# A change to a kernel

A Trainium2 kernel in Tile for eight cores. Each change is traced through the code before it is run; then its result is given, and at the end why.

## The inputs

From the reference program:

~~~python
kernel_name = 'mk_flamingo_gated_d2_seqx_r4_ef8174'
~~~

The reference program's inputs, by name, type and shape, before any split over the cores:

~~~text
x: bfloat16 [16, 112, 256]
ctx_1024: bfloat16 [16, 375, 256]
g_xattn: bfloat16 [2]
g_ffn: bfloat16 [2]
L0_xattn_ln_gamma: bfloat16 [256]
L0_xattn_ln_beta: bfloat16 [256]
L0_xattn_w_q: bfloat16 [256, 1024]
L0_xattn_w_kv: bfloat16 [256, 2048]
L0_xattn_w_out: bfloat16 [1024, 256]
L0_xattn_b_out: bfloat16 [256]
L0_xattn_gate: bfloat16 [1]
L0_ffn_w_freq_real: bfloat16 [256, 256]
L0_ffn_w_freq_imag: bfloat16 [256, 256]
L0_ffn_bias: bfloat16 [256]
L1_xattn_Wq: bfloat16 [256, 256]
L1_xattn_bq: bfloat16 [256]
L1_xattn_Wk: bfloat16 [256, 256]
L1_xattn_bk: bfloat16 [256]
L1_xattn_Wv: bfloat16 [256, 256]
L1_xattn_bv: bfloat16 [256]
L1_ffn_scale: bfloat16 [256]
L1_ffn_gate_w: bfloat16 [16, 256]
L1_ffn_gate_b: bfloat16 [16]
L1_ffn_mlp1_w: bfloat16 [16, 512, 256]
L1_ffn_mlp1_b: bfloat16 [16, 512]
L1_ffn_mlp2_w: bfloat16 [16, 256, 256]
L1_ffn_mlp2_b: bfloat16 [16, 256]
~~~

## The kernel

This version passes the check below.

~~~python
import ml_dtypes
import numpy as np
import concourse.bass as bass
from concourse import mybir
CORES = ("core_a", "core_b", "hbm")
BF = mybir.dt.bfloat16
F32 = mybir.dt.float32
FH = mybir.dt.float16
ALU = mybir.AluOpType
ACT = mybir.ActivationFunctionType
NB = 2
S = 112
D = 256
SK = 375
KC = 125
NC3 = 3
NH = 16
E = 16
EPS = 1e-5
def input_shard_spec():
    return {"x": (CORES, None, None), "ctx_1024": (CORES, None, None)}
def _dft_constants():
    n = np.arange(D)
    ang = 2 * np.pi * ((n[:, None] * n[None, :]) % D) / D
    c, s = np.cos(ang), np.sin(ang)
    return np.stack([c, s, -s], axis=1).astype(np.float16)
def kernel(tc, ins, outs):
    nc = tc.nc
    out = outs[0]
    V, SC, PL, PE, SP = nc.vector, nc.scalar, nc.gpsimd, nc.tensor, nc.sync
    dft_d = nc.inline_tensor(_dft_constants(), name="dft_consts")
    ident_d = nc.inline_tensor(np.eye(128).astype(ml_dtypes.bfloat16), name="ident_const")
    with (
        tc.sbuf_pool(name="cst", bufs=1) as cst,
        tc.sbuf_pool(name="wk", bufs=2) as wk,
        tc.psum_pool(name="psum", bufs=5) as psp,
        tc.psum_pool(name="psc", bufs=2) as psc,
        tc.psum_pool(name="psy", bufs=1) as psy,
    ):
        def ps(shape, dt=F32):
            return psp.tile(shape, dt, name="ps", tag="ps")
        def pc(shape, dt=F32):
            return psc.tile(shape, dt, name="pc", tag="pc")
        def ct(shape, dt, name):
            return cst.tile(shape, dt, name=name)
        def colvec(eng, name, dram):
            t = ct([128, 2], BF, name)
            with nc.allow_non_contiguous_dma(reason="small per-partition vector"):
                eng.dma_start(out=t[:], in_=dram[:].rearrange("(k p) -> p k", p=128))
            return t
        def bcast(eng, name, dram, n, parts):
            t = ct([parts, n], BF, name)
            eng.dma_start(out=t[:], in_=dram[:].unsqueeze(0).to_broadcast([parts, n]))
            return t
        ident = ct([128, 128], BF, "ident")
        ctx = ct([KC, NB * NC3, D], BF, "ctx")
        x = ct([S, NB, D], BF, "x")
        wq = ct([128, 2, 1024], BF, "wq")
        wkv = ct([128, 2, 2048], BF, "wkv")
        wout = ct([128, 8, D], BF, "wout")
        SC.dma_start(out=x[:], in_=ins["x"][:, :, :].rearrange("b p d -> p b d"))
        SP.dma_start(out=ident[:], in_=ident_d[:, :])
        SP.dma_start(out=ctx[:], in_=ins["ctx_1024"][:, :, :].rearrange("b (c p) d -> p (b c) d", p=KC))
        gamma = colvec(PL, "gamma", ins["L0_xattn_ln_gamma"])
        beta = colvec(PL, "beta", ins["L0_xattn_ln_beta"])
        SC.dma_start(out=wq[:], in_=ins["L0_xattn_w_q"][:, :].rearrange("(k p) n -> p k n", p=128))
        wkv_d = ins["L0_xattn_w_kv"][:, :].rearrange("(k p) n -> p k n", p=128)
        SP.dma_start(out=wkv[:, :, 0:512], in_=wkv_d[:, :, 0:512])
        SP.dma_start(out=wkv[:, :, 1024:1536], in_=wkv_d[:, :, 1024:1536])
        SP.dma_start(out=wkv[:, :, 512:1024], in_=wkv_d[:, :, 512:1024])
        SP.dma_start(out=wkv[:, :, 1536:2048], in_=wkv_d[:, :, 1536:2048])
        gx = bcast(SC, "gx", ins["g_xattn"], 2, 128)
        gf = bcast(SC, "gf", ins["g_ffn"], 2, 128)
        gt = bcast(SC, "gt", ins["L0_xattn_gate"], 1, 128)
        identh = ct([128, 128], FH, "identh")
        V.tensor_copy(out=identh[:], in_=ident[:])
        nhalf = ct([128, 2], F32, "nhalf")
        V.memset(nhalf[:], -0.5)
        qbd = ct([128, NB, 8, 2, S], FH, "qbd")
        V.memset(qbd[:], 0.0)
        v = ct([KC, NB, NC3, NH, 65], BF, "v")
        V.memset(v[:, :, :, :, 64:65], 1.0)
        v1 = ct([KC, NB, NC3, 257], BF, "v1")
        V.memset(v1[:, :, :, 256:257], 1.0)
        th = ct([128, 5], F32, "th")
        SC.activation(out=th[:, 0:2], in_=gx[:], func=ACT.Tanh)
        SC.activation(out=th[:, 2:4], in_=gf[:], func=ACT.Tanh)
        SC.activation(out=th[:, 4:5], in_=gt[:], func=ACT.Tanh)
        def stats(src):
            st = wk.tile([S, 6], F32, name="bnst")
            V.bn_stats(out=st[:], in_=src)
            mv = wk.tile([S, 2], F32, name="bnmv", bufs=4)
            V.bn_aggr(out=mv[:], in_=st[:])
            return mv
        def rsqrt(src):
            n = src.shape[-1]
            r = wk.tile([S, 2], F32, name="rstd", bufs=4)
            PL.tensor_tensor(out=r[:, 0:n], in0=src, in1=nhalf[0:S, 0:n], op=ALU.pow)
            return r
        def affine(src, a, b):
            t = wk.tile([S, 1], F32, name="veps", bufs=4)
            V.tensor_scalar(out=t[:], in0=src, scalar1=a, scalar2=b, op0=ALU.mult, op1=ALU.add)
            return t
        def normalize(dst, src, mv, r):
            V.tensor_scalar(out=dst, in0=src, scalar1=mv[:, 0:1], scalar2=r, op0=ALU.subtract, op1=ALU.mult)
        def transpose2(src, evac):
            p = pc([128, 2, S], FH)
            for kk in range(2):
                PE.transpose(out=p[:, kk, :], in_=src[:, kk * 128:(kk + 1) * 128], identity=identh[0:S, 0:S])
            evac(p)
        xnT = ct([128, 2, NB, S], FH, "xnT")
        for b in range(NB):
            mv = stats(x[:, b, :])
            ve = affine(mv[:, 1:2], 1.0 + EPS, EPS * EPS)
            r = rsqrt(ve[:])
            xn = wk.tile([S, D], FH, name="xn")
            normalize(xn[:], x[:, b, :], mv, r[:, 0:1])
            def ev(p, b=b):
                for kk in range(2):
                    V.tensor_scalar(out=xnT[:, kk, b, :], in0=p[:, kk, :], scalar1=gamma[:, kk:kk + 1],
                                    scalar2=beta[:, kk:kk + 1], op0=ALU.mult, op1=ALU.add)
            transpose2(xn, ev)
        ctxT = ct([128, 2, NB, SK], BF, "ctxT")
        for b in range(NB):
            for kk in range(2):
                p = ps([128, NC3, 128], BF)
                for c in range(NC3):
                    PE.transpose(out=p[:, c, 0:KC], in_=ctx[:, b * NC3 + c, kk * 128:(kk + 1) * 128],
                                 identity=ident[0:KC, 0:KC])
                cp = V.tensor_copy if kk else SC.copy
                cp(out=ctxT[:, kk, b, :].rearrange("p (c n) -> p c n", c=NC3), in_=p[:, :, 0:KC])
        for o2 in range(4):
            p = ps([128, 2, NB, S])
            for oo in range(2):
                oc = o2 * 2 + oo
                for kk in range(2):
                    PE.matmul(out=p[:, oo, :, :], lhsT=wq[:, kk, oc * 128:(oc + 1) * 128], rhs=xnT[:, kk, :, :],
                              start=kk == 0, stop=kk == 1)
            for hf in range(2):
                rows = slice(hf * 64, hf * 64 + 64)
                cp = V.tensor_copy if hf else SC.copy
                cp(out=qbd[rows, :, o2 * 2:o2 * 2 + 2, hf, :].rearrange("p b o s -> p o b s"), in_=p[rows, :, :, :])
        SP.dma_start(out=wout[:], in_=ins["L0_xattn_w_out"][:, :].rearrange("(k p) n -> p k n", p=128))
        bout = bcast(SP, "bout", ins["L0_xattn_b_out"], D, S)
        dft = ct([128, 2, 3, D], FH, "dft")
        wre = ct([128, 2, D], BF, "wre")
        wim = ct([128, 2, D], BF, "wim")
        SP.dma_start(out=dft[:], in_=dft_d[:, :, :].rearrange("(k p) t n -> p k t n", p=128))
        SP.dma_start(out=wre[:], in_=ins["L0_ffn_w_freq_real"][:, :].rearrange("(k p) n -> p k n", p=128))
        SP.dma_start(out=wim[:], in_=ins["L0_ffn_w_freq_imag"][:, :].rearrange("(k p) n -> p k n", p=128))
        l1wv = ct([128, 2, D], BF, "l1wv")
        SP.dma_start(out=l1wv[:], in_=ins["L1_xattn_Wv"][:, :].rearrange("(k p) n -> p k n", p=128))
        fbias = bcast(PL, "fbias", ins["L0_ffn_bias"], D, S)
        bq = colvec(PL, "bq", ins["L1_xattn_bq"])
        bv = bcast(PL, "bv", ins["L1_xattn_bv"], D, S)
        rsc = colvec(SP, "rsc", ins["L1_ffn_scale"])
        gw = ct([E, D], BF, "gw")
        SP.dma_start(out=gw[:], in_=ins["L1_ffn_gate_w"][:, :])
        b1 = ct([E, 512], BF, "b1")
        SP.dma_start(out=b1[:], in_=ins["L1_ffn_mlp1_b"][:, :])
        gbias = bcast(SP, "gbias", ins["L1_ffn_gate_b"], E, S)
        b2 = ct([128, D], BF, "b2")
        V.memset(b2[:], 0.0)
        SP.dma_start(out=b2[0:E, :], in_=ins["L1_ffn_mlp2_b"][:, :])
        l1wqT = ct([128, 2, D], BF, "l1wqT")
        SP.dma_start_transpose(out=l1wqT[:], in_=ins["L1_xattn_Wq"][:, :])
        l1wkT = ct([128, 2, D], BF, "l1wkT")
        SP.dma_start_transpose(out=l1wkT[:], in_=ins["L1_xattn_Wk"][:, :])
        EG = 4
        w1T, w2T = [], []
        w1d = ins["L1_ffn_mlp1_w"][:, :, :].rearrange("e i h -> (e i) h")
        w2d = ins["L1_ffn_mlp2_w"][:, :, :].rearrange("e h i -> (e h) i")
        for g in range(E // EG):
            t1 = ct([128, 2, EG * 512], BF, f"w1T{g}")
            SP.dma_start_transpose(out=t1[:], in_=w1d[g * EG * 512:(g + 1) * EG * 512, :])
            t2 = ct([128, 2, EG * 256], BF, f"w2T{g}")
            SP.dma_start_transpose(out=t2[:], in_=w2d[g * EG * 256:(g + 1) * EG * 256, :])
            w1T.append(t1)
            w2T.append(t2)
        c0 = ct([128, 1], F32, "c0")
        PL.tensor_tensor(out=c0[:], in0=th[:, 0:1], in1=th[:, 4:5], op=ALU.mult)
        c1, c2, c3 = th[:, 2:3], th[:, 1:2], th[:, 3:4]
        def scaled(name, src, c):
            t = ct([S, D], F32, name)
            PL.tensor_scalar(out=t[:], in0=src[:], scalar1=c[0:S, :], scalar2=None, op0=ALU.mult)
            return t
        bout_s = scaled("bout_s", bout, c0)
        xb0 = []
        for b in range(NB):
            t = ct([S, D], F32, f"xb0_{b}")
            PL.tensor_tensor(out=t[:], in0=x[:, b, :], in1=bout_s[:], op=ALU.add)
            xb0.append(t)
        fb_s = scaled("fb_s", fbias, c1)
        bv_s = scaled("bv_s", bv, c2)
        kT = ct([128, NB, 8, SK], FH, "kT")
        x1s, x1fs = [None] * NB, [None] * NB
        def attention(b):
            pT = wk.tile([KC, 8 * NC3 * 2 * S + 16], BF, name="pT", tag=f"pT{b}", bufs=1)
            V.memset(pT[:, 8 * NC3 * 2 * S:], 0.0)
            att = wk.tile([S, NH, 64], FH, name="att")
            def kproj(oc):
                p = ps([128, SK])
                for kk in range(2):
                    PE.matmul(out=p[:], lhsT=wkv[:, kk, oc * 128:(oc + 1) * 128], rhs=ctxT[:, kk, b, :],
                              start=kk == 0, stop=kk == 1)
                V.tensor_copy(out=kT[:, b, oc, :], in_=p[:])
            def vproj(i):
                hf, c = divmod(i, NC3)
                p = ps([KC, 8, 64])
                for kk in range(2):
                    PE.matmul(out=p[:], lhsT=ctxT[:, kk, b, c * KC:(c + 1) * KC],
                              rhs=wkv[:, kk, 1024 + hf * 512:1024 + (hf + 1) * 512], start=kk == 0, stop=kk == 1)
                cp = V.tensor_copy if i % 2 else SC.copy
                cp(out=v[:, b, c, hf * 8:hf * 8 + 8, 0:64], in_=p[:])
            def scores(u):
                p = ps([KC, 2, 2 * S])
                for t in range(2):
                    pr, c = divmod(u * 2 + t, NC3)
                    PE.matmul(out=p[:, t, :], lhsT=kT[:, b, pr, c * KC:(c + 1) * KC], rhs=qbd[:, b, pr, :, :],
                              start=True, stop=True)
                SC.activation(out=pT[:, u * 4 * S:(u + 1) * 4 * S], in_=p[:].rearrange("p a s -> p (a s)"),
                              func=ACT.Exp, scale=0.125)
            def values(g):
                p = ps([128, 4, 65])
                for hh in range(4):
                    h = g * 4 + hh
                    for c in range(NC3):
                        off = ((h // 2) * NC3 + c) * 2 * S + (h % 2) * S
                        PE.matmul(out=p[:, hh, :], lhsT=pT[:, off:off + 128], rhs=v[:, b, c, h, :],
                                  start=c == 0, stop=c == 2)
                rc = wk.tile([S, 4], F32, name="rc")
                V.reciprocal(out=rc[:], in_=p[0:S, :, 64])
                V.tensor_tensor(out=att[:, g * 4:g * 4 + 4, :], in0=p[0:S, :, 0:64],
                                in1=rc[:].unsqueeze(2).to_broadcast([S, 4, 64]), op=ALU.mult)
            kproj(0)
            kproj(1)
            for pr2 in range(4):
                for u in range(pr2 * 3, pr2 * 3 + 3):
                    scores(u)
                if pr2 < 3:
                    kproj(2 * pr2 + 2)
                    kproj(2 * pr2 + 3)
                if pr2 < 2:
                    for i in range(NC3):
                        vproj(pr2 * NC3 + i)
                if pr2:
                    values(pr2 - 1)
            values(3)
            attT = wk.tile([128, 8, S], FH, name="attT")
            af = att[:].rearrange("p h d -> p (h d)")
            for q in range(2):
                p = ps([128, 4, S], FH)
                for j in range(4):
                    jj = q * 4 + j
                    PE.transpose(out=p[:, j, :], in_=af[:, jj * 128:(jj + 1) * 128], identity=identh[0:S, 0:S])
                V.tensor_copy(out=attT[:, q * 4:q * 4 + 4, :], in_=p[:])
            p = ps([S, D])
            for j in range(8):
                PE.matmul(out=p[:], lhsT=attT[:, j, :], rhs=wout[:, j, :], start=j == 0, stop=j == 7)
            x1 = ct([S, D], F32, f"x1_{b}")
            V.scalar_tensor_tensor(out=x1[:], in0=p[:], scalar=c0[0:S, :], in1=xb0[b][:], op0=ALU.mult, op1=ALU.add)
            x1f = ct([S, D], F32, f"x1f_{b}")
            PL.tensor_tensor(out=x1f[:], in0=x1[:], in1=fb_s[:], op=ALU.add)
            x1s[b], x1fs[b] = x1, x1f
        arT = ct([128, 2, D], FH, "arT")
        aiT = ct([128, 2, D], FH, "aiT")
        mm = ct([128, 2, D], FH, "mm")
        wqk = ct([128, 2, D], FH, "wqk")
        bqk = ct([128, 2], F32, "bqk")
        gwT = ct([128, 2, E], BF, "gwT")
        b1T = ct([128, 4, E], F32, "b1T")
        b1m = ct([128, 4, E], F32, "b1m")
        def spectral_matrix():
            for oc in range(2):
                for dst, t0, t1 in ((arT, (wre, 0), (wim, 1)), (aiT, (wim, 0), (wre, 2))):
                    p = ps([128, D])
                    n = 0
                    for w, t in (t0, t1):
                        for kk in range(2):
                            PE.matmul(out=p[:], lhsT=w[:, kk, oc * 128:(oc + 1) * 128], rhs=dft[:, kk, t, :],
                                      start=n == 0, stop=n == 3)
                            n += 1
                    SC.copy(out=dst[:, oc, :], in_=p[:])
            for nk in range(2):
                p = ps([128, D])
                n = 0
                for a, t in ((arT, 0), (aiT, 2)):
                    for kk in range(2):
                        PE.matmul(out=p[:], lhsT=a[:, kk, nk * 128:(nk + 1) * 128], rhs=dft[:, kk, t, :],
                                  start=n == 0, stop=n == 3)
                        n += 1
                SC.mul(out=mm[:, nk, :], in_=p[:], mul=1.0 / D)
        def score_matrix():
            p = ps([128, 2, D])
            for oc in range(2):
                for kk in range(2):
                    PE.matmul(out=p[:, oc, :], lhsT=l1wqT[:, kk, oc * 128:(oc + 1) * 128], rhs=l1wkT[:, kk, :],
                              start=kk == 0, stop=kk == 1)
            SC.copy(out=wqk[:], in_=p[:])
            p = ps([128, 2])
            for oc in range(2):
                for kk in range(2):
                    PE.matmul(out=p[:, oc:oc + 1], lhsT=l1wkT[:, kk, oc * 128:(oc + 1) * 128], rhs=bq[:, kk:kk + 1],
                              start=kk == 0, stop=kk == 1)
            V.tensor_copy(out=bqk[:], in_=p[:])
        def keys_values(b):
            for c in range(NC3):
                p = ps([KC, D])
                for kk in range(2):
                    PE.matmul(out=p[:], lhsT=ctxT[:, kk, b, c * KC:(c + 1) * KC], rhs=l1wv[:, kk, :],
                              start=kk == 0, stop=kk == 1)
                SC.copy(out=v1[:, b, c, 0:256], in_=p[:])
        def small_transposes():
            p = ps([128, 6, E], BF)
            for kk in range(2):
                PE.transpose(out=p[:, kk, :], in_=gw[:, kk * 128:(kk + 1) * 128], identity=ident[0:E, 0:E])
            b1v = b1[:].rearrange("e (j i t) -> e j t i", j=2, t=2)
            for j in range(2):
                for t in range(2):
                    PE.transpose(out=p[:, 2 + j * 2 + t, :], in_=b1v[:, j, t, :], identity=ident[0:E, 0:E])
            V.tensor_copy(out=gwT[:], in_=p[:, 0:2, :])
            V.tensor_copy(out=b1T[:], in_=p[:, 2:6, :])
            V.tensor_scalar(out=b1m[:], in0=p[:, 2:6, :], scalar1=-7.0, scalar2=None, op0=ALU.add)
        tT = ct([128, 2, NB, S], FH, "tT")
        rT = ct([128, NB, S], BF, "rT")
        gbc = ct([128, NB, E, S], BF, "gbc")
        xrs = [None] * NB
        last_exp = [None] * NB
        last_pool = [None]
        def chain(b):
            mv = stats(x1s[b][:])
            ve = affine(mv[:, 1:2], 1.0, EPS)
            r = rsqrt(ve[:])
            xn = wk.tile([S, D], FH, name="xn")
            normalize(xn[:], x1s[b][:], mv, r[:, 0:1])
            nT = wk.tile([128, 2, S], FH, name="nT")
            transpose2(xn, lambda p: V.tensor_copy(out=nT[:], in_=p[:]))
            p = pc([S, D])
            for kk in range(2):
                PE.matmul(out=p[:], lhsT=nT[:, kk, :], rhs=mm[:, kk, :], start=kk == 0, stop=kk == 1)
            x2 = ct([S, D], F32, f"x2_{b}")
            V.scalar_tensor_tensor(out=x2[:], in0=p[:], scalar=c1[0:S, :], in1=x1fs[b][:], op0=ALU.mult, op1=ALU.add)
            x2v = ct([S, D], F32, f"x2v_{b}")
            PL.tensor_tensor(out=x2v[:], in0=x2[:], in1=bv_s[:], op=ALU.add)
            mv = stats(x2[:])
            ve = affine(mv[:, 1:2], 1.0, EPS)
            r = rsqrt(ve[:])
            xn = wk.tile([S, D], FH, name="xn")
            normalize(xn[:], x2[:], mv, r[:, 0:1])
            nT = wk.tile([128, 2, S], FH, name="nT")
            transpose2(xn, lambda p: V.tensor_copy(out=nT[:], in_=p[:]))
            q1T = wk.tile([128, 2, S], FH, name="q1T")
            p = pc([128, 2, S])
            for oc in range(2):
                for kk in range(2):
                    PE.matmul(out=p[:, oc, :], lhsT=wqk[:, kk, oc * 128:(oc + 1) * 128], rhs=nT[:, kk, :],
                              start=kk == 0, stop=kk == 1)
            for oc in range(2):
                V.tensor_scalar(out=q1T[:, oc, :], in0=p[:, oc, :], scalar1=bqk[:, oc:oc + 1], scalar2=None, op0=ALU.add)
            p = pc([KC, NC3, S])
            for c in range(NC3):
                for kk in range(2):
                    PE.matmul(out=p[:, c, :], lhsT=ctxT[:, kk, b, c * KC:(c + 1) * KC], rhs=q1T[:, kk, :],
                              start=kk == 0, stop=kk == 1)
            p1 = wk.tile([KC, NC3, S], BF, name="p1")
            last_exp[b] = SC.activation(out=p1[:], in_=p[:], func=ACT.Exp, scale=1.0 / 16.0)
            p = pc([S, 257])
            for c in range(NC3):
                PE.matmul(out=p[:], lhsT=p1[:, c, :], rhs=v1[:, b, c, :], start=c == 0, stop=c == 2)
            rc = wk.tile([S, 1], F32, name="rc1")
            V.reciprocal(out=rc[:], in_=p[:, 256:257])
            rc2 = wk.tile([S, 1], F32, name="rc2")
            V.tensor_tensor(out=rc2[:], in0=rc[:], in1=c2[0:S, :], op=ALU.mult)
            x3 = ct([S, D], F32, f"x3_{b}")
            V.scalar_tensor_tensor(out=x3[:], in0=p[:, 0:256], scalar=rc2[:], in1=x2v[:], op0=ALU.mult, op1=ALU.add)
            mv = stats(x3[:])
            ve2 = wk.tile([S, 2], F32, name="ve2")
            V.tensor_scalar(out=ve2[:, 0:1], in0=mv[:, 1:2], scalar1=1.0 + EPS, scalar2=EPS * EPS, op0=ALU.mult, op1=ALU.add)
            V.tensor_scalar(out=ve2[:, 1:2], in0=mv[:, 1:2], scalar1=1.0, scalar2=EPS, op0=ALU.mult, op1=ALU.add)
            r = rsqrt(ve2[:])
            xn = wk.tile([S, D], FH, name="xn")
            normalize(xn[:], x3[:], mv, r[:, 0:1])
            def ev(p):
                for kk in range(2):
                    V.tensor_scalar(out=tT[:, kk, b, :], in0=p[:, kk, :], scalar1=rsc[:, kk:kk + 1], scalar2=None, op0=ALU.mult)
            transpose2(xn, ev)
            p = pc([S, E])
            for kk in range(2):
                PE.matmul(out=p[:], lhsT=tT[:, kk, b, :], rhs=gwT[:, kk, :], start=kk == 0, stop=kk == 1)
            g = wk.tile([S, E], F32, name="glog")
            V.tensor_tensor(out=g[:], in0=p[:], in1=gbias[:], op=ALU.add)
            m8 = wk.tile([S, 8], F32, name="m8")
            V.max(out=m8[:], in_=g[:])
            gm = wk.tile([S, E], F32, name="gm")
            V.tensor_scalar(out=gm[:], in0=g[:], scalar1=m8[:, 0:1], scalar2=None, op0=ALU.subtract)
            ge = wk.tile([S, E], F32, name="ge")
            V.tensor_scalar(out=ge[:], in0=g[:], scalar1=m8[:, 3:4], scalar2=None, op0=ALU.is_ge)
            ex = wk.tile([S, E], F32, name="ex")
            last_exp[b] = SC.activation(out=ex[:], in_=gm[:], func=ACT.Exp)
            exm = wk.tile([S, E], F32, name="exm")
            sm = wk.tile([S, 1], F32, name="sm")
            V.scalar_tensor_tensor(out=exm[:], in0=ex[:], scalar=1.0, in1=ge[:], op0=ALU.mult, op1=ALU.mult, accum_out=sm[:])
            rs = wk.tile([S, 1], F32, name="rs")
            V.reciprocal(out=rs[:], in_=sm[:])
            rt = wk.tile([S, 128], BF, name="rt")
            V.memset(rt[:, E:], 0.0)
            V.tensor_scalar(out=rt[:, 0:E], in0=exm[:], scalar1=rs[:], scalar2=None, op0=ALU.mult)
            p = pc([128, S], BF)
            PE.transpose(out=p[:], in_=rt[:], identity=ident[0:S, 0:S])
            V.tensor_copy(out=rT[:, b, :], in_=p[:])
            for e4 in range(E // 4):
                p = pc([128, 4, S])
                for t in range(4):
                    e = e4 * 4 + t
                    PE.matmul(out=p[:, t, :], lhsT=ident[:, e:e + 1].to_broadcast([128, 128]), rhs=rT[:, b, :], start=True, stop=True)
                SC.mul(out=gbc[:, b, e4 * 4:e4 * 4 + 4, :], in_=p[:], mul=1.0 / 1.702)
            n3 = wk.tile([S, D], F32, name="n3")
            PL.tensor_scalar(out=n3[:], in0=x3[:], scalar1=mv[:, 0:1], scalar2=r[:, 1:2], op0=ALU.subtract, op1=ALU.mult)
            n3c = wk.tile([S, D], F32, name="n3c")
            PL.tensor_scalar(out=n3c[:], in0=n3[:], scalar1=c3[0:S, :], scalar2=None, op0=ALU.mult)
            xr = ct([S, D], F32, f"xr_{b}")
            PL.tensor_tensor(out=xr[:], in0=n3c[:], in1=x3[:], op=ALU.add)
            xrs[b] = xr
        yb = psy.tile([S, NB, D], F32, name="yb")
        ys = [yb[:, b, :] for b in range(NB)]
        left = [E] * NB
        def order_after(inst, first):
            tc.add_manual_dep(inst.ins, first.ins.name,
                              mybir.DependencyInfo(mybir.DependencyClass.NoSync, mybir.DependencyReason.DATA),
                              reason="one activation table set at a time")
        def expert(e, bs, silu):
            nb = len(bs)
            b0 = bs[0]
            n = nb * S
            w1 = w1T[e // EG][:].rearrange("p k (e i t) -> p k e t i", e=EG, t=2)
            w2 = w2T[e // EG][:].rearrange("p k (e h) -> p k e h", e=EG)
            el = e % EG
            if nb == 1:
                p = ps([128, 2, 2, n])
                hp = [p[:, 0, :, :], p[:, 1, :, :]]
            else:
                hp = [ps([128, 2, n])[:], ps([128, 2, n])[:]]
            for t in (1, 0):
                for j in range(2):
                    for kk in range(2):
                        PE.matmul(out=hp[t][:, j, :], lhsT=w1[:, kk, el, t, j * 128:(j + 1) * 128],
                                  rhs=tT[:, kk, b0:b0 + nb, :], start=kk == 0, stop=kk == 1)
            def wt(nm):
                return wk.tile([128, 2, n], BF, name=nm, bufs=3)[:]
            gl, li, sg, l1, s1, s2 = wt("gl"), wt("li"), wt("sg"), wt("l1"), wt("s1"), wt("s2")
            for j in range(2):
                SC.activation(out=li[:, j, :], in_=hp[1][:, j, :], func=ACT.Relu, bias=b1m[:, j * 2 + 1, e:e + 1])
            V.tensor_scalar(out=l1, in0=li, scalar1=0.0, scalar2=8.0, op0=ALU.min, op1=ALU.add)
            gb = gbc[:, b0:b0 + nb, e, :].unsqueeze(1).to_broadcast([128, 2, nb, S])
            last_pool[0] = PL.tensor_tensor(out=s1.rearrange("p j (b s) -> p j b s", b=nb), in0=l1.rearrange("p j (b s) -> p j b s", b=nb),
                             in1=gb, op=ALU.mult)
            for j in range(2):
                V.tensor_scalar(out=gl[:, j, :], in0=hp[0][:, j, :], scalar1=b1T[:, j * 2, e:e + 1], scalar2=7.0,
                                op0=ALU.add, op1=ALU.min)
            if silu:
                a = SC.activation(out=sg, in_=gl, func=ACT.Silu, scale=1.702)
                order_after(a, last_exp[NB - 1])
            else:
                th1, u = wt("th1"), wt("u")
                SC.activation(out=th1, in_=gl, func=ACT.Tanh, scale=0.851)
                V.tensor_scalar(out=u, in0=th1, scalar1=0.851, scalar2=0.851, op0=ALU.mult, op1=ALU.add)
                V.tensor_tensor(out=sg, in0=u, in1=gl, op=ALU.mult)
            V.tensor_tensor(out=s2, in0=sg, in1=s1, op=ALU.mult)
            for i, b in enumerate(bs):
                left[b] -= 1
                for j in range(2):
                    PE.matmul(out=ys[b], lhsT=s2[:, j, i * S:(i + 1) * S], rhs=w2[:, j, el, :],
                              start=False, stop=(left[b] == 0 and j == 1), skip_group_check=True)
        GROUPS = [list(range(8))]
        res = [ct([S, D], BF, f"res{b}") for b in range(NB)]
        every = [wk.tile([S, 8, D], BF, name=f"every{b}", tag=f"pT{b}", bufs=1) for b in range(NB)]
        def start_y(b):
            PE.matmul(out=ys[b], lhsT=rT[:, b, :], rhs=b2[:], start=False, stop=False, skip_group_check=True)
        def finish(b):
            V.scalar_tensor_tensor(out=res[b][:], in0=ys[b], scalar=c3[0:S, :], in1=xrs[b][:], op0=ALU.mult, op1=ALU.add)
        zz = ct([1, 640], BF, "zz")
        V.memset(zz[:], 0.0)
        PE.matmul(out=yb[:], lhsT=zz[:, 0:S], rhs=zz[:, 128:640], start=True, stop=False, skip_group_check=True)
        attention(0)
        spectral_matrix()
        score_matrix()
        keys_values(0)
        small_transposes()
        chain(0)
        attention(1)
        keys_values(1)
        chain(1)
        K = 8
        start_y(0)
        start_y(1)
        for e in range(K):
            expert(e, [0], False)
        tc.hold_ready_signals(GROUPS, last_pool[0].ins)
        with tc.collective(replica_groups=GROUPS, shared_outs=[t[:] for t in every], sems=NB) as cc:
            incs = []
            for e in range(K, E):
                expert(e, [0, 1], True)
            finish(0)
            incs.append(cc.remote_dma_broadcast_einops(every[0][:], res[0][:], remote_sem=cc.sems[0], repeat="R p f -> S p R f"))
            for e in range(K):
                expert(e, [1], True)
            finish(1)
            incs.append(cc.remote_dma_broadcast_einops(every[1][:], res[1][:], remote_sem=cc.sems[1], repeat="R p f -> S p R f"))
            for b in range(NB):
                cc.wait_inc(cc.sems[b], incs[b], acquire=[every[b][:]])
        for b in range(NB):
            SP.dma_start(out=out[:, :, :].rearrange("(r b) p d -> b p r d", b=NB)[b], in_=every[b][:])
~~~

## The check

Each version is built for the chip and then run in the instruction-level simulator with its race detector on. The run must end, and the outputs must be finite and agree with the reference within bounds. A version can fail by a data race, a semaphore race, a deadlock, NaN or inf, wrong values, a read of memory that it has not written, or a refusal by the build. The simulator fills memory that was never written with NaN and refuses most reads of bytes that still belong to an earlier tile. Tile gives a tile its slot at its first write; tiles of one tag take their slots in the order in which the code first writes them, while other ready work may be reordered; a deadlock over slots is found when the kernel is built. The race detector takes semaphore waits and drains, with what follows from them, as order. Queue order serves between TensorE's matmuls and transposes, except in the row-tile case below; on another engine it does not order a compute instruction's write after an earlier compute instruction's read, whatever the distance. It also counts as data races, when nothing orders them, two engines on one PSUM bank and 32-partition quadrant, reads included; two matmuls from different row tiles of one tiling mode into one bank and quadrant; and two Pool instructions in which different Q7 cores both read or both write the same 16 partitions, the cores being counted from each operand's start partition. A wait on an engine's compute instruction covers its earlier compute instructions. Most reads of SBUF or PSUM bytes last written under another tensor's name are refused, padding included.

## Change 1, to the kernel above

~~~diff
--- before.py
+++ after.py
@@ -495,6 +495,13 @@
         start_y(1)
         for e in range(K):
             expert(e, [0], False)
+        flg = ct([1, 1], mybir.dt.int32, "flg")
+        V.tensor_scalar(out=flg[:], in0=xrs[1][0:1, 0:1], scalar1=1e30, scalar2=None, op0=ALU.is_ge)
+        bad = nc.values_load(flg[:], min_val=0, max_val=1)
+        with tc.If(bad > 0):
+            sv = list(xrs), list(last_exp)
+            chain(1)
+            xrs[:], last_exp[:] = sv
         tc.hold_ready_signals(GROUPS, last_pool[0].ins)
         with tc.collective(replica_groups=GROUPS, shared_outs=[t[:] for t in every], sems=NB) as cc:
             incs = []
~~~

### Trace

1. One hunk, placed between the K=8 single-batch experts on b=0 and `tc.hold_ready_signals`.
   - New tile `flg`, [1,1] int32, in pool `cst` (bufs=1, SBUF), written by a Vector `tensor_scalar` that reads `xrs[1][0:1, 0:1]`.
   - `nc.values_load` of `flg` into `bad`.
   - `tc.If(bad > 0)` holding a second trace of `chain(1)`. This touches the `wk` tags, the `pc` PSUM tag, the `cst` names `x2_1`, `x2v_1`, `x3_1`, `xr_1`, and slices b=1 of `tT`, `rT`, `gbc`.
   - Python lists `xrs` and `last_exp` are saved before the second chain and put back after it.

2. The flag. `V.tensor_scalar(out=flg[:], in0=xrs[1][0:1, 0:1], scalar1=1e30, scalar2=None, op0=ALU.is_ge)` reads fp32 from SBUF and writes one 4-byte element to SBUF. The Trainium skill says the Vector engine computes in fp32 internally, and 0 or 1 converts exactly to int32. The source was written by the first `chain(1)` through `PL.tensor_tensor(out=xr[:], ...)`, under the same tile name, so no unwritten byte is read. `flg` is a new name with one first write and its own slot. The value lies in 0..1, matching `min_val=0, max_val=1`. This part closes.

3. Branch taken at run time? For sane inputs `xr` is far below 1e30, so `bad` is 0 and the body is skipped. The body is nevertheless traced and its tiles receive slots when the kernel is built, so its allocations count regardless of the value.

4. Rotating tags inside the body. `bnst`, `bnmv`, `veps`, `rstd`, `xn`, `nT`, `q1T`, `p1`, `rc1`, `glog` and the others have 2 or 4 slots in `wk`. Their earlier tiles have all their readers before the block, so each can be released. The `pc` tag has 2 banks, and the readers of its earlier tiles also come before the block. These close.

5. Names in `cst`, where `ct` calls `cst.tile(shape, dt, name=name)` with bufs=1. Does the name act as the tag? In `wk`, `xn` is created again and again by name and rotates over 2 slots, so yes. Each of `x2_1`, `x2v_1`, `x3_1`, `xr_1` therefore has exactly one slot, and the second `chain(1)` makes a second tile for each.
   - `x2_1`: last read of the first tile is in `stats`, `normalize` and the `x2v` add of the first chain. Releasable.
   - `x2v_1`: last read is the `x3` accumulation. Releasable.
   - `x3_1`: last read is `PL.tensor_tensor(out=xr[:], in0=n3c[:], in1=x3[:], ...)`. Releasable.
   - `xr_1`: readers are the new flag instruction and whatever uses `xrs[1]` later.

6. Which tile does `xrs[1]` name later? `sv = list(xrs), list(last_exp)` holds the first `xr_1`; `chain(1)` ends with `xrs[b] = xr`, the second tile; then `xrs[:], last_exp[:] = sv` restores the first. Hence `finish(1)`, with `in1=xrs[b][:]`, reads the first `xr_1` after the block. The first tile's release depends on that read.

7. Can `finish(1)` come before the second `xr_1` is written? It reads `ys[1]`, accumulated by experts 8..15 with `[0, 1]` and experts 0..7 with `[1]`. Expert 8 has `rhs=tT[:, kk, b0:b0 + nb, :]` with b0=0, nb=2, so it reads `tT` at b=1. The block writes `tT[:, kk, 1, :]` in `ev` and `gbc[:, 1, ...]` too. Those reads follow the block's writes, so expert 8 must wait for the block. The block is scheduled as one unit and cannot be split around the outside experts.

8. The circle: the block's write of the second `xr_1` needs the only slot; the slot needs the first `xr_1` released; release needs `finish(1)`; `finish(1)` needs experts 8..15 on b=1; these need the block. No schedule breaks it, and a runtime value of `bad` does not enter.

9. Remaining places. `last_exp[NB - 1]` is restored to the first chain's Exp outside the block, so the Silu ordering edges point at an instruction outside the conditional. `last_pool[0]` is set only in `expert`, so `hold_ready_signals` sees the same instruction as before. `every[1]` takes slot `pT1` after `attention(1)`; the new chain does not use that tag.

10. Weighing: the flag, the rotating tags and the ordering edges close. The `xr_1` slot cycle holds on every schedule and is met while slots are handed out at build time, ahead of any simulation. The forecast is a deadlock over slots.

Verdict before the run: it deadlocks (chance of passing: 5 in 100).

### Result

The version deadlocked.

~~~text
concourse.bass_interp.DeadlockException: Deadlock detected!
Tile xr_1_1434 (needed by I-1301, BassTileConditionalBlock from kernel.py::501) is waiting for a slot of tag 'xr_1' (without tag= or offset=, a tile's tag is its name) of pool 'cst' (bufs=1); all of that tag's slots are held by xr_1_1049.
If the tiles on a line above must be live at the same time, raise bufs= for their tag or give some of them another tag.
Core 0, ins I-1442, InstMatmult from kernel.py::446 deadlocked waiting for instruction I-1380, InstTensorScalarPtr from kernel.py::385 to complete in instruction I-1442
Core 0, ins I-1443, InstMatmult from kernel.py::446 deadlocked waiting for instruction I-1381, InstTensorScalarPtr from kernel.py::385 to complete in instruction I-1443
Core 0, ins I-1443, InstMatmult from kernel.py::446 deadlocked waiting for instruction I-1442, InstMatmult from kernel.py::446 to start in instruction I-1443
Core 0, ins I-1444, InstMatmult from kernel.py::446 deadlocked waiting for instruction I-1443, InstMatmult from kernel.py::446 to start in instruction I-1444
Core 0, ins I-1446, InstMatmult from kernel.py::446 deadlocked waiting fo
~~~

## Why change 1 failed

Another version passed the same check. Against the failing version:

~~~diff
--- before.py
+++ after.py
@@ -41,8 +41,11 @@
             return psp.tile(shape, dt, name="ps", tag="ps")
         def pc(shape, dt=F32):
             return psc.tile(shape, dt, name="pc", tag="pc")
+        made = {}
         def ct(shape, dt, name):
-            return cst.tile(shape, dt, name=name)
+            if name not in made:
+                made[name] = cst.tile(shape, dt, name=name)
+            return made[name]
         def colvec(eng, name, dram):
             t = ct([128, 2], BF, name)
             with nc.allow_non_contiguous_dma(reason="small per-partition vector"):
~~~

The message reports that `xr_1_1434`, needed by the conditional block, waits for the one slot of tag 'xr_1' in pool 'cst' (bufs=1), held by `xr_1_1049`. The rule that a tile without `tag=` or `offset=` takes its name as tag comes from the message.

The added `chain(1)` runs `xr = ct([S, D], F32, f"xr_{b}")` a second time, and `ct` calls `cst.tile` each time, so a second tile is created under the same tag. The line `xrs[:], last_exp[:] = sv` then puts the first tile back, and `finish(1)` reads it through `in1=xrs[b][:]` after the block. The first tile stays live until then.

`finish(1)` needs `ys[1]` from the experts. Experts 8 to 15 use `[0, 1]` and later experts 0 to 7 use `[1]`; all read `tT` at b=1, which the block rewrites in `tT[:, kk, b, :]`. So the block waits for the slot, the slot for `finish(1)`, and `finish(1)` for the block. The listed matmuls waiting on `InstTensorScalarPtr` are likely those experts waiting for the `tT` writes. The value of `bad` plays no part, since the body is scheduled in any case.

In the repair, `made = {}` and `if name not in made:` make the second trace reuse the first `xr_1`, so one tile serves both. This cures the cycle: no second slot is asked for.

On a chip. The build stops while the instructions are being ordered, so no program exists and nothing reaches a chip.

The trace in hindsight. The forecast was right, by the true cause. Steps 5 to 8 decided it: one slot per name in `cst`, the restored list entry keeping the first `xr_1` live, and the experts tying `finish(1)` to the block. The message confirms the inference in step 5 that the name is the tag, and the build-time stop forecast in step 10. Step 4's finding that rotating tags release is consistent with the message, which names only 'xr_1'.

To carry over. When a traced helper is called a second time, look for tiles it makes under a fixed name in a pool with bufs=1, and check whether the first tile is still read after the new call by work that itself waits for that call.
